# Second layer norm of the routed tokens: in-place residual sum, shared statistics buffers, groups scaled in pairs, and a new order of work on ScalarE, VectorE and TensorE

A Trainium2 kernel in raw Bass, reviewed for correctness before it was run.

## The reference

~~~python
import numpy as np
import jax
import jax.numpy as jnp
def _softmax(x, axis=-1):
    return jax.nn.softmax(x, axis=axis)
def _gelu(x):
    return jax.nn.gelu(x, approximate=True)
def _silu(x):
    return jax.nn.silu(x)
def _sigmoid(x):
    return jax.nn.sigmoid(x)
def _layernorm(x, axis=-1, eps=1e-05):
    m = jnp.mean(x, axis=axis, keepdims=True)
    v = jnp.var(x, axis=axis, keepdims=True)
    return (x - m) / jnp.sqrt(v + eps)
def _scatter_add(tgt, idx, src, axis=0):
    return tgt.at[idx].add(src)
def _segment_sum(src, seg, n):
    return jax.ops.segment_sum(src, seg, n)
kernel_name = 'mk_gps_d1_gnn_r32_007abe'
def setup_inputs(seed: int=0):
    np.random.seed(seed)
    _w = jnp.asarray
    def _rec_inputs():
        import jax
        import jax.numpy as jnp
        _gk = jax.random.key(seed)
        x = -0.0002117 + 1 * jax.random.normal(jax.random.fold_in(_gk, 1), (3125, 256), jnp.float32)
        _s = jax.random.randint(jax.random.fold_in(_gk, 2), (25000,), 0, 3125, jnp.int32)
        _d = jax.random.randint(jax.random.fold_in(_gk, 3), (25000,), 0, 3125, jnp.int32)
        _loop = jnp.arange(3125, dtype=jnp.int32)
        src = jnp.concatenate([_s, _d, _loop])
        dst = jnp.concatenate([_d, _s, _loop])
        _o = jnp.argsort(dst, stable=True)
        src = src[_o]
        dst = dst[_o]
        return (x, src, dst)
    x, src, dst = _rec_inputs()
    def _L0_gnn_setup():
        import jax, jax.numpy as jnp
        import numpy as np
        N_NODES = 3125
        N_EDGES = 100000
        D = 256
        key = jax.random.key(seed)
        ks = jax.random.split(key, 6)
        x = jax.random.normal(ks[0], (N_NODES, D), dtype=jnp.float32)
        edge_src = jax.random.randint(ks[1], (N_EDGES,), 0, N_NODES, dtype=jnp.int32)
        edge_dst = jax.random.randint(ks[2], (N_EDGES,), 0, N_NODES, dtype=jnp.int32)
        w = jnp.ones((1,), dtype=jnp.float32) * 3.0
        W1 = jax.random.normal(ks[3], (64, D), dtype=jnp.float32) * 0.05
        W2 = jax.random.normal(ks[4], (32, 64), dtype=jnp.float32) * 0.1
        W3 = jax.random.normal(ks[5], (D, 32), dtype=jnp.float32) * 0.1
        return {'x': x, 'edge_src': edge_src, 'edge_dst': edge_dst, 'w': w, 'W1': W1, 'W2': W2, 'W3': W3}
    _L0_gnn_all = _L0_gnn_setup()
    _L0_gnn_in = {k: v for k, v in _L0_gnn_all.items() if k in ('w', 'W1', 'W2', 'W3')}
    del _L0_gnn_all
    def _L0_mix_setup():
        import jax, jax.numpy as jnp
        import numpy as np
        NUM_HEADS = 8
        key = jax.random.key(seed)
        ks = jax.random.split(key, 5)
        B, N, C = (8, 512, 256)
        x = jax.random.normal(ks[0], (B, N, C), dtype=jnp.float32)
        Wq = jax.random.normal(ks[1], (C, C), dtype=jnp.float32) * 0.02
        Wkv = jax.random.normal(ks[2], (2 * C, C), dtype=jnp.float32) * 0.02
        Wproj = jax.random.normal(ks[3], (C, C), dtype=jnp.float32) * 0.02
        bproj = jnp.zeros((C,), dtype=jnp.float32)
        return {'x': x, 'Wq': Wq, 'Wkv': Wkv, 'Wproj': Wproj, 'bproj': bproj}
    _L0_mix_all = _L0_mix_setup()
    _L0_mix_in = {k: v for k, v in _L0_mix_all.items() if k in ('Wq', 'Wkv', 'Wproj', 'bproj')}
    del _L0_mix_all
    def _L0_ffn_setup():
        import jax, jax.numpy as jnp
        import numpy as np
        NUM_EXPERTS = 8
        TOP_K = 2
        B, S, D = (8, 256, 256)
        def _moe(tokens, router_w, w1, b1, w2, b2):
            N = tokens.shape[0]
            E = router_w.shape[0]
            logits = tokens.astype(jnp.float32) @ router_w.astype(jnp.float32).T
            probs = jax.nn.softmax(logits, axis=-1)
            rw, re = jax.lax.top_k(probs, TOP_K)
            if TOP_K > 1:
                rw = rw / jnp.maximum(rw.sum(-1, keepdims=True), 1e-12)
            rw = rw.astype(tokens.dtype)
            combine = jnp.zeros((N, E), tokens.dtype).at[jnp.arange(N)[:, None], re].set(rw)
            out = tokens
            for e in range(E):
                h = jax.nn.gelu(tokens @ w1[e] + b1[e], approximate=False)
                y = h @ w2[e] + b2[e]
                out = out + combine[:, e:e + 1] * y
            return out
        key = jax.random.key(seed)
        ks = jax.random.split(key, 4)
        scale = 1.0 / np.sqrt(D).astype(np.float32)
        return {'input_embeddings': jax.random.normal(ks[0], (B, S, D), jnp.float32), 'router_w': jax.random.normal(ks[1], (NUM_EXPERTS, D), jnp.float32) * scale, 'w1': jax.random.normal(ks[2], (NUM_EXPERTS, D, D), jnp.float32) * scale, 'b1': jnp.zeros((NUM_EXPERTS, D), jnp.float32), 'w2': jax.random.normal(ks[3], (NUM_EXPERTS, D, D), jnp.float32) * scale, 'b2': jnp.zeros((NUM_EXPERTS, D), jnp.float32)}
    _L0_ffn_all = _L0_ffn_setup()
    _L0_ffn_in = {k: v for k, v in _L0_ffn_all.items() if k in ('router_w', 'w1', 'b1', 'w2', 'b2')}
    del _L0_ffn_all
    return {'x': x, 'src': src, 'dst': dst, 'L0_gnn_w': _L0_gnn_in['w'], 'L0_gnn_W1': _L0_gnn_in['W1'], 'L0_gnn_W2': _L0_gnn_in['W2'], 'L0_gnn_W3': _L0_gnn_in['W3'], 'L0_mix_Wq': _L0_mix_in['Wq'], 'L0_mix_Wkv': _L0_mix_in['Wkv'], 'L0_mix_Wproj': _L0_mix_in['Wproj'], 'L0_mix_bproj': _L0_mix_in['bproj'], 'L0_ffn_router_w': _L0_ffn_in['router_w'], 'L0_ffn_w1': _L0_ffn_in['w1'], 'L0_ffn_b1': _L0_ffn_in['b1'], 'L0_ffn_w2': _L0_ffn_in['w2'], 'L0_ffn_b2': _L0_ffn_in['b2']}
def reference(x, src, dst, L0_gnn_w, L0_gnn_W1, L0_gnn_W2, L0_gnn_W3, L0_mix_Wq, L0_mix_Wkv, L0_mix_Wproj, L0_mix_bproj, L0_ffn_router_w, L0_ffn_w1, L0_ffn_b1, L0_ffn_w2, L0_ffn_b2):
    import jax
    import jax.numpy as jnp
    def _L0_gnn_ref(x, edge_src, edge_dst, w, W1, W2, W3):
        import jax, jax.numpy as jnp
        import numpy as np
        N_NODES = 3125
        N_EDGES = 100000
        D = 256
        agg = jax.ops.segment_sum(x[edge_dst], edge_src, num_segments=N_NODES)
        y = agg + w * x
        h = jax.nn.relu(jnp.einsum('nd,hd->nh', y, W1))
        h = jax.nn.relu(jnp.einsum('nh,gh->ng', h, W2))
        h = jax.nn.relu(jnp.einsum('ng,og->no', h, W3))
        return h + x
    def _L0_mix_ref(x, Wq, Wkv, Wproj, bproj):
        import jax, jax.numpy as jnp
        import numpy as np
        NUM_HEADS = 8
        B, N, C = x.shape
        h = NUM_HEADS
        d = C // h
        q = jnp.einsum('bnc,oc->bno', x, Wq).reshape(B, N, h, d).transpose(0, 2, 1, 3)
        kv = jnp.einsum('bnc,oc->bno', x, Wkv).reshape(B, N, 2, h, d)
        k = kv[:, :, 0].transpose(0, 2, 1, 3)
        v = kv[:, :, 1].transpose(0, 2, 1, 3)
        q = jax.nn.elu(q) + 1.0
        k = jax.nn.elu(k) + 1.0
        k_sum = k.sum(axis=2)
        D_inv = 1.0 / jnp.maximum(jnp.einsum('bhnd,bhd->bhn', q, k_sum), 1e-06)
        context = jnp.einsum('bhnd,bhne->bhde', k, v)
        attn = jnp.einsum('bhnd,bhde->bhne', q, context) * D_inv[..., None]
        out = attn.transpose(0, 2, 1, 3).reshape(B, N, C)
        out = jnp.einsum('bnc,oc->bno', out, Wproj) + bproj
        return out
    def _L0_ffn_ref(input_embeddings, router_w, w1, b1, w2, b2):
        import jax, jax.numpy as jnp
        import numpy as np
        NUM_EXPERTS = 8
        TOP_K = 2
        B, S, D = (8, 256, 256)
        def _moe(tokens, router_w, w1, b1, w2, b2):
            N = tokens.shape[0]
            E = router_w.shape[0]
            logits = tokens.astype(jnp.float32) @ router_w.astype(jnp.float32).T
            probs = jax.nn.softmax(logits, axis=-1)
            rw, re = jax.lax.top_k(probs, TOP_K)
            if TOP_K > 1:
                rw = rw / jnp.maximum(rw.sum(-1, keepdims=True), 1e-12)
            rw = rw.astype(tokens.dtype)
            combine = jnp.zeros((N, E), tokens.dtype).at[jnp.arange(N)[:, None], re].set(rw)
            out = tokens
            for e in range(E):
                h = jax.nn.gelu(tokens @ w1[e] + b1[e], approximate=False)
                y = h @ w2[e] + b2[e]
                out = out + combine[:, e:e + 1] * y
            return out
        b, s, d = input_embeddings.shape
        tokens = input_embeddings.reshape(b * s, d)
        return _moe(tokens, router_w, w1, b1, w2, b2).reshape(b, s, d)
    xn = _layernorm(x, axis=-1)
    x = x + _L0_gnn_ref(xn, src, dst, L0_gnn_w, L0_gnn_W1, L0_gnn_W2, L0_gnn_W3) + _L0_mix_ref(xn[None], L0_mix_Wq, L0_mix_Wkv, L0_mix_Wproj, L0_mix_bproj)[0]
    x = x + _L0_ffn_ref(_layernorm(x, axis=-1)[None], L0_ffn_router_w, L0_ffn_w1, L0_ffn_b1, L0_ffn_w2, L0_ffn_b2)[0]
    return x
_drawn_inputs = setup_inputs
def setup_inputs(seed=0):
    import zlib
    import numpy as np
    out = dict(_drawn_inputs(seed))
    spreads = {'L0_mix_bproj': (0.0, 0.1), 'L0_ffn_b1': (0.0, 0.497), 'L0_ffn_b2': (0.0, 0.336)}
    factors = {'L0_mix_Wq': 8.0, 'L0_mix_Wkv': 8.0, 'L0_mix_Wproj': 8.0}
    for name, (base, spread) in spreads.items():
        noise = np.random.default_rng([zlib.crc32(name.encode()), seed]).standard_normal(out[name].shape)
        drawn = base * np.exp(spread * noise) if base else spread * noise
        out[name] = jnp.asarray(drawn.astype(out[name].dtype))
    for name, factor in factors.items():
        out[name] = (out[name] * factor).astype(out[name].dtype)
    return out
~~~

## The kernel before

This version passed the check below.

Parts that the change does not touch are left out, as marked.

~~~python
from contextlib import ExitStack
import concourse.bass as bass
import concourse.mybir as mybir
from concourse.alu_op_type import AluOpType as ALU
F32, F16, BF16 = mybir.dt.float32, mybir.dt.float16, mybir.dt.bfloat16
F32R = mybir.dt.float32r
I32, U32 = mybir.dt.int32, mybir.dt.uint32
ACT = mybir.ActivationFunctionType
AX_X = mybir.AxisListType.X
N, D = 3125, 256
NE = 53125
TP = 125
NT = N // TP
J = 5
G = NT // J
EC = NE // TP
P = 128
H1, H2 = 64, 32
NX = 8
HD = 32
NH = D // HD
EPS = 1e-5
MAGIC = 12582912.0
CB = 2 * TP
ROW = D + 6
PART, WIDE = ROW, ROW + D
TOKEN, NEXT, W_LOW, W_HIGH, MEAN, SPAN = range(D, D + 6)
W = 5
NG = N // W
NB = NG // TP
GT = TP // W
CODE = 16384
KW = 126
BLOCKS = [(0, 4), (4, 8), (8, 12), (12, 16), (16, 20), (20, 24), (24, 25)]
NBLK = len(BLOCKS)
HALF_TILES = 12
MC = 31
ROUT = [(0, 2), (2, 7), (7, 12), (12, 17), (17, 22), (22, 25)]
NR = len(ROUT)
BEHIND = 3
EARLY_COUNTS = {21: (0,), 22: (1, 2), 23: (3, 4), 24: (5, 6)}
XB = 8
NCH = 2 * MC
CAP = 27 * TP
FRONT = 2 * TP
NULLS = MC - -(-N // P)
RR = NX * CAP + NULLS * P
NOWHERE = 65536.0
CTX0 = 128
assert CAP >= FRONT + N and FRONT >= P and CAP % TP == 0
assert NG == NB * TP and GT * W == TP and NE % TP == 0
def build(nc, a, out):
    ztab = nc.dram_tensor("ztab", (N, 3 * H1), BF16, kind="Internal").ap()
    codes = nc.dram_tensor("codes", (NE, 1), F32, kind="Internal").ap()
    xs = nc.dram_tensor("xs", (RR + (P - TP) * NT, ROW), F32, kind="Internal").ap()
    xs_next = nc.dram_tensor("xs_next", (RR, WIDE), F32, kind="Internal").ap()
    with ExitStack() as ctx:
        def sb(name, shape, dt=F32):
            return ctx.enter_context(nc.sbuf_tensor(name, shape, dt))
        def sem(name):
            return ctx.enter_context(nc.semaphore(name))
        bank = [ctx.enter_context(nc.psum_tensor(f"bank{i}", [P, 512], F32)) for i in range(8)]
# ... lines 63 to 72 left out
        class Region:
            def __init__(self, name, words):
                self.t, self.at, self.words = sb(name, [P, words]), 0, words
            def restart(self, at=0):
                self.at = at
                return self
            def take(self, rows, n, dt=F32):
                words = n if dt in (F32, I32) else (n + 1) // 2
                v = self.t[0:rows, self.at:self.at + words]
                self.at += words
                assert self.at <= self.words
                return v if dt == F32 else v.bitcast(dt)[:, 0:n]
        rows = sb("rows", [P, NT, ROW])
        xb = rows[0:TP, :, 0:D]
        r = Region("region_z", NT * H1 + NT * 3 * H1 // 2)
        z = r.take(TP, NT * H1).rearrange("p (t h) -> p t h", t=NT)
        zparts = r.take(TP, NT * 3 * H1, BF16).rearrange("p (t s h) -> p t s h", t=NT, s=3)
        r.restart()
        h2T = r.take(3 * H2, 2 * G * TP)
        r = Region("region_q", NT * 2 * TP)
# ... lines 93 to 99 left out
        adjT = r.take(P, 2 * NT * P, BF16).rearrange("p (s t n) -> p s t n", s=2, t=NT)
        r.restart(adjT_at)
        xn = r.take(TP, 4 * (D + 1)).rearrange("p (s d) -> p s d", s=4)
        xnT = r.take(P, 4 * TP).rearrange("p (s k n) -> p s k n", s=2, k=2)
        ek = r.take(TP, 2 * D).rearrange("p (s d) -> p s d", s=2)
        rk = r.take(TP, 2 * D).rearrange("p (s d) -> p s d", s=2)
        kb = r.take(TP, 2 * D).rearrange("p (s d) -> p s d", s=2)
        assert r.at <= adjT_at + NT * P
        r.restart(adjT_at - 2 - NT * P // 2)
        eq = r.take(P, 4 * TP).rearrange("p (s n) -> p s n", s=2)
        rq = r.take(P, 4 * TP).rearrange("p (s n) -> p s n", s=2)
        assert r.at <= adjT_at - 2
        r.restart()
        xch = r.take(P, XB * WIDE).rearrange("p (s d) -> p s d", s=XB)
        r.restart()
        h1T = r.take(P, (HALF_TILES + 1) * TP)
        x2 = r.take(TP, 3 * J * D).rearrange("p (s j d) -> p s j d", s=3, j=J)
        tkT = r.take(P, 4 * J * TP).rearrange("p (s k n) -> p s k n", s=2, k=2)
        xT = r.take(P, 2 * D).rearrange("p (s d) -> p s d", s=2)
        hT = r.take(P, 2 * D).rearrange("p (s d) -> p s d", s=2)
        to_row = r.take(P, NCH, I32)
        past = r.take(1, 2 * MC * NX).rearrange("p (r c x) -> p r c x", r=2, c=MC)
        passed_by = r.take(1, MC * NX).rearrange("p (c x) -> p c x", c=MC)
        expert_f, prior, first_row = (r.take(1, 2 * MC).rearrange("p (r c) -> p r c", r=2) for _ in range(3))
        need = r.take(1, MC)
        upto = r.take(1, 2 * NX * NX).rearrange("p (r x y) -> p r x y", r=2, x=NX)
        oh = r.take(TP, NT * 2 * NX, BF16).rearrange("p (t r x) -> p t r x", t=NT, r=2)
        r.restart()
        spill_rows = r.take(TP, 3 * H1, BF16).rearrange("p (s h) -> p s h", s=3)
        spill_l = r.take(TP, TP, BF16)
        spill_t = r.take(TP, NT + 1, BF16)[:, 0:NT]
        spill_dst = r.take(TP, 1, I32)
        spill_rhs = r.take(TP, N + 1, BF16)[:, 0:N]
        WROW = 4 * D + 2
# ... lines 134 to 141 left out
        below = r.take(TP, NB * (EC + 1), F16).rearrange("p (b n) -> p b n", b=NB)[:, :, 0:EC]
        r.restart()
        w_all = r.take(P, NX * WROW).rearrange("p (e f) -> p e f", e=NX)
        r = Region("region_c", 3 * WROW + 3 * D // 2 + 260)
# ... lines 146 to 148 left out
        keyf = r.take(P, NG)
        r.restart()
        keyed = r.take(P, 2 * D).rearrange("p (c d) -> p c d", c=2)
        r.restart()
        wc = r.take(P, 3 * WROW).rearrange("p (s f) -> p s f", s=3)
        b2c = r.take(P, 3 * D, BF16).rearrange("p (s f) -> p s f", s=3)
# ... lines 155 to 176 left out
        group_code = sb("group_code", [TP, NB])
        epsc = sb("epsc", [TP, 1])
        warm = sb("warm", [TP, 1])
        ones16 = sb("ones16", [P, P], BF16)
        before = sb("before", [TP, TP], BF16)
        token_of = sb("token_of", [TP, NT])
        base = sb("base", [TP, 2 * NX])
        null = sb("null", [P, WIDE])
        b2own = sb("b2own", [P, NX * D // P])
        b2left = sb("b2left", [P, NX * D // P])
# ... lines 187 to 194 left out
        mv = sb("mv", [TP, NT, 2])
        std = sb("std", [TP, NT])
        rstd = sb("rstd", [TP, NT])
        rstd1 = sb("rstd1", [TP, NT])
        shift = sb("shift", [TP, NT])
        ahead = sb("ahead", [TP, NB])
        row_f = sb("row_f", [TP, NB])
        row_i = sb("row_i", [TP, NB], I32)
        start_f = sb("start_f", [TP, NB])
        start_i = sb("start_i", [TP, NB], I32)
        held = sb("held", [TP, 1])
        unheld = sb("unheld", [P, 1])
        spill = sb("spill", [P, 1], I32)
        keys = sb("keys", [P, NG, 2], BF16)
        locs = sb("locs", [P, NG, 2], BF16)
        zr = sb("zr", [TP, J, H1])
        mout = sb("mout", [P, 2, D])
        mctx = sb("mctx", [P, 2, P])
        ksum = sb("ksum", [P, 2])
        ksum_of = sb("ksum_of", [P, 2, NH])
        den = sb("den", [TP, 2, 2 * NH])
        wide = sb("wide", [TP, 2, D])
        qn = sb("qn", [P, 2, 2 * TP])
        stats2 = sb("stats2", [TP, 2, J, 6])
        std2 = sb("std2", [TP, 2, J])
        rstd2 = sb("rstd2", [TP, 2, J])
        shift2 = sb("shift2", [TP, 2, J])
        lg = sb("lg", [TP, J, NX])
        top = sb("top", [TP, J, NX])
        top_at = sb("top_at", [TP, J, NX], U32)
        role = sb("role", [TP, J, 2])
        first = sb("first", [TP, J, 2])
        ex = sb("ex", [TP, J])
        exs = sb("exs", [TP, J])
        cum = sb("cum", [TP, 2 * NX], BF16)
        place = sb("place", [TP, J, 2 * NX])
        slot_f = sb("slot_f", [TP, J])
        slot_i = sb("slot_i", [P, NT, 1], I32)
        held_of = sb("held_of", [1, 2, NX])
        nch = sb("nch", [1, 2, NX])
        ends = sb("ends", [1, 2, NX])
        expert_i = sb("expert_i", [1, 2 * MC], I32)
# ... lines 237 to 308 left out
        def _(sp):
            def load_x(g):
                tiles = a["x"].rearrange("(g t p) d -> g p t d", p=TP, g=G)[g]
                sp.dma_start(xb[0:112, g * J:(g + 1) * J, :], tiles[0:112]).then_inc(x_in[g], 16)
                sp.dma_start(xb[112:TP, g * J:(g + 1) * J, :], tiles[112:TP]).then_inc(x_in[g], 16)
            for g in range(3):
                load_x(g)
# ... lines 316 to 359 left out
            def load_chunk(c):
                at = sp.value_load(row_of[0:1, c:c + 1], min_val=0, max_val=RR - P)
                if c >= XB:
                    sp.wait_ge(added[c % XB], c // XB * 16)
                if c < MC:
                    sp.dma_start(xch[:, c % XB, 0:ROW], xs[bass.ds(at, P), :]).then_inc(xch_in[c % XB], 16)
                else:
                    sp.wait_ge(landed, sp.value_load(need_of[0:1, c - MC:c - MC + 1], min_val=1, max_val=MC))
                    sp.dma_start(xch[:, c % XB, :], xs_next[bass.ds(at, P), :]).then_inc(xch_in[c % XB], 16)
            sp.wait_ge(table_done, 1)
            sp.wait_ge(nulls_stored, (2 + 2 * NX) * 16)
# ... lines 371 to 373 left out
            for s in range(XB):
                sp.wait_ge(added[s], len(range(s, NCH, XB)) * 16)
        @block.gpsimd
        def _(pool):
            nc.gpsimd.memset(epsc[:], EPS).then_inc(eps_set, 1)
            nc.gpsimd.memset(ident[:], 0.0).then_inc(pool_step, 1)
            nc.gpsimd.memset(same_head[:], 1.0).then_inc(pool_step, 1)
# ... lines 381 to 389 left out
            nc.gpsimd.memset(b2all[:], 0.0).then_inc(rows_set, 1)
            nc.gpsimd.memset(rows[0:TP, :, D:ROW], 0.0).then_inc(rows_set, 1)
            pool.wait_ge(pool_step, 2)
            nc.gpsimd.affine_select(out=ident[:], in_=ident[:], compare_op=ALU.not_equal, fill=1.0, base=0,
# ... lines 394 to 411 left out
            def set_tables():
# ... lines 413 to 428 left out
                pool.wait_ge(rows_set, 4)
                nc.gpsimd.tensor_copy(rows[0:TP, :, D], token_of[:]).then_inc(rows_set, 1)
            def keep(t):
                pool.wait_ge(xn_done, t + 1)
# ... lines 433 to 475 left out
            for t in range(NT):
# ... lines 477 to 482 left out
                if t == 0:
                    pool.wait_ge(mix_in, 32)
                    pool.wait_ge(xn_added, NT)
                nc.gpsimd.tensor_tensor(xb[:, t, :], xb[:, t, :], bp[:], ALU.add).then_inc(bp_added, 1)
            pool.wait_ge(spill_known, 1)
            with pool.If(pool.value_load(spill[0:1, 0:1], min_val=0, max_val=1) > 0):
# ... lines 489 to 497 left out
                    pool.wait_ge(spill_copied, c + 1)
                    pool.sem_inc(passed, 1)
                    nc.gpsimd.indirect_dma_start(
                        spill_rows.rearrange("p s h -> p (s h)"), None, ztab,
                        bass.IndirectOffsetOnAxis(spill_dst, 0)).then_inc(spill_landed, 16)
                pool.wait_ge(spill_summed, EC + 1)
            for b in range(NB):
                pool.wait_ge(rows_in[b], 16)
                pool.wait_ge(wins_landed[b], 16)
            def send(t):
                nc.gpsimd.indirect_dma_start(xs, bass.IndirectOffsetOnAxis(slot_i[:, t, 0:1], 0),
                                             rows[:, t, :], None).then_inc(sent, 16)
            pool.wait_ge(spare_rows, 16)
            for g, (lo, hi) in enumerate(ROUT):
                pool.wait_ge(tk_done, hi)
                pool.wait_ge(span_done, g + 1)
                pool.wait_ge(slot_done, g + 1)
                for t in range(lo, hi):
                    send(t)
            def hand_on(c):
                pool.wait_ge(ys_done, c + 1)
                nc.gpsimd.indirect_dma_start(xs_next, bass.IndirectOffsetOnAxis(to_row[:, c:c + 1], 0),
                                             xch[:, c % XB, :], None, bounds_check=RR - 1, oob_is_err=False
                                             ).then_inc(added[c % XB], 16)
            def write_rows(c):
                pool.wait_ge(ys_done, c + 1)
                nc.gpsimd.indirect_dma_start(out, bass.IndirectOffsetOnAxis(to_row[:, c:c + 1], 0),
                                             xch[:, c % XB, PART:WIDE], None, bounds_check=N - 1, oob_is_err=False
                                             ).then_inc(added[c % XB], 16)
            def pass_on(c):
                pool.wait_ge(added[c % XB], (c // XB + 1) * 16)
                pool.sem_inc(landed, 1)
            for c in range(MC):
# ... lines 531 to 538 left out
        def _(act):
# ... lines 540 to 542 left out
            act.wait_ge(eps_set, 1)
            nc.scalar.activation(warm[:], epsc[:], ACT.Sqrt)
            act.wait_ge(stats_done, 1)
            nc.scalar.activation(std[:, 0:J], mv[:, 0:J, 1], ACT.Sqrt, bias=epsc[:]).then_inc(std_done, 1)
            def copy_transposed(t):
                act.wait_ge(t1_ready, t + 1)
# ... lines 549 to 578 left out
            for t in range(NT):
                if t in (1, 8):
                    lo, hi = (J, 3 * J) if t == 1 else (3 * J, NT)
                    act.wait_ge(stats_done, 2 if t == 1 else 3)
                    nc.scalar.activation(std[:, lo:hi], mv[:, lo:hi, 1], ACT.Sqrt, bias=epsc[:]).then_inc(std_done, 1)
                if t + 1 < NT:
                    copy_transposed(t + 1)
# ... lines 586 to 588 left out
            for n in range(NBLK, NBLK * NT):
                if n == 2 * NBLK + 3:
                    act.wait_ge(mout_ready, 1)
                    nc.scalar.copy(mout[:].rearrange("p c d -> p (c d)"), mix_ps[:]).then_inc(mout_done, 1)
                store_chunks(n)
            act.wait_ge(agg_ready, 1)
            for j in range(2):
                nc.scalar.activation(h1T[:, j * 4 * TP:(j + 1) * 4 * TP], agg[j][:, 0:4 * TP], ACT.Relu
                                     ).then_inc(h1_done, 1)
            act.wait_ge(g2_ready, 1)
            nc.scalar.activation(h2_at(0, 3)[0:64], ps_at(m0, 0, 3)[0:64], ACT.Relu)
            nc.scalar.activation(h2_at(1, 2)[64:96], ps_at(m0, 1, 2)[64:96], ACT.Relu).then_inc(h2_act, 1)
            act.wait_ge(g2_ready, 3)
            nc.scalar.activation(h2_at(5, 9)[0:64], ps_at(h0, 0, 4)[0:64], ACT.Relu)
            nc.scalar.activation(h2_at(5, 9, 2)[64:96], ps_at(h0, 0, 4, 2)[64:96], ACT.Relu).then_inc(h2_act, 1)
            def token_scale(g):
                lo, hi = ROUT[g]
                act.wait_ge(var2_done, g + 1)
                if g >= 2:
                    act.wait_ge(shift2_done, g - 1)
                nc.scalar.activation(std2[:, g % 2, 0:hi - lo], rows[0:TP, lo:hi, SPAN], ACT.Sqrt, bias=epsc[:]
                                     ).then_inc(std2_done, 1)
                act.wait_ge(std2_done, g + 1)
                nc.scalar.activation(rows[0:TP, lo:hi, SPAN], std2[:, g % 2, 0:hi - lo], ACT.Identity,
                                     bias=ones[:, 0:1]).then_inc(span_done, 1)
            def normalize_tokens(g):
                lo, hi = ROUT[g]
                act.wait_ge(shift2_done, g + 1)
                for j in range(hi - lo):
                    nc.scalar.activation(xb[:, lo + j, :], x2[:, g % 3, j, :], ACT.Identity,
                                         scale=rstd2[:, g % 2, j:j + 1], bias=shift2[:, g % 2, j:j + 1]).then_inc(tk_done, 1)
            def copy_tokens(g):
                n = ROUT[g][1] - ROUT[g][0]
                wide = min(n, 4) * TP
                if g >= 2:
                    act.wait_ge(lg_ready, g - 1)
                act.wait_ge(t3_ready, g + 1)
                for k, ps in enumerate((m0, m1)):
                    nc.scalar.copy(tkT[:, g % 2, k, 0:wide], ps[:, 0:wide]).then_inc(tkT_done, 1)
                if n == J:
                    nc.scalar.copy(tkT[:, g % 2, :, 4 * TP:5 * TP], h0[:, 0:CB].rearrange("p (k n) -> p k n", k=2)
                                   ).then_inc(tkT_done, 1)
            token_scale(0)
            normalize_tokens(0)
            copy_tokens(0)
            token_scale(1)
            for g in range(NR):
                n = ROUT[g][1] - ROUT[g][0]
                if g + 1 < NR:
                    normalize_tokens(g + 1)
                act.wait_ge(diff_done, g + 1)
                nc.scalar.activation(ex[:, 0:n], ex[:, 0:n], ACT.Exp).then_inc(ex_done, 1)
                if g + 1 < NR:
                    copy_tokens(g + 1)
                if g + 2 < NR:
                    token_scale(g + 2)
            def copy_x(c):
                act.wait_ge(xt_ready, c + 1)
                if c >= 2:
                    act.wait_ge(hid_ready, c - 1)
                nc.scalar.copy(xT[:, c % 2, :], xt_ps[c % 2][:, 0:D]).then_inc(xT_done, 1)
            def gelu(c):
                act.wait_ge(hid_ready, c + 1)
                act.wait_ge(w_copied, c + 1)
                if c >= 2:
                    act.wait_ge(y_ready, c - 1)
                for f in range(2):
                    last = nc.scalar.activation(hT[:, c % 2, f * P:(f + 1) * P], hid_ps[c % 2][:, f * P:(f + 1) * P],
                                                ACT.Gelu, bias=wc[:, c % 3, 4 * D + f:4 * D + f + 1])
                last.then_inc(gelu_done, 1)
            def restore(c):
                s = c % XB
                nc.scalar.activation(xch[:, s, PART:WIDE], xch[:, s, 0:D], ACT.Identity,
                                     scale=xch[:, s, SPAN:SPAN + 1], bias=xch[:, s, MEAN:MEAN + 1]).then_inc(restored, 1)
            nc.scalar.activation(warm[:], epsc[:], ACT.Gelu)
            copy_x(0)
            for c in range(NCH):
# ... lines 666 to 668 left out
                if c < MC:
                    act.wait_ge(xch_in[c % XB], (c // XB + 1) * 16)
                    restore(c)
        @block.vector
        def _(dve):
# ... lines 674 to 678 left out
            def moments(t0, t1, first):
                for t in range(t0, t1):
                    if t % J == 0:
                        dve.wait_ge(x_in[t // J], 32)
                    last = nc.vector.bn_stats(stats[:, t, :], xb[:, t, :])
                link(last)
                for t in range(first, t1):
# ... lines 686 to 846 left out
            def invert(t):
# ... lines 848 to 854 left out
                link(nc.vector.tensor_scalar(den[:, 0, heads], den_ps, 1e-6, None, ALU.max))
                nc.vector.reciprocal(den[:, 1, heads], den[:, 0, heads]).then_inc(den_inv, 1)
            dve.wait_ge(ctx_ready, 1)
            nc.vector.memset(ksum_of[:], 0.0)
# ... lines 859 to 899 left out
            with dve.If(dve.value_load(spill[0:1, 0:1], min_val=0, max_val=1) > 0):
# ... lines 901 to 913 left out
                dve.wait_ge(spill_summed, EC)
            def relu(to, got):
                return nc.vector.tensor_scalar(to, got, 0.0, None, ALU.max)
            dve.wait_ge(agg_ready, 1)
            relu(h1T[:, 2 * 4 * TP:3 * 4 * TP], agg[2][:, 0:4 * TP])
            relu(h1T[0:H1, 3 * 4 * TP:3 * 4 * TP + TP], lg_ps[0:H1, 0:TP]).then_inc(h1_dve, 1)
            mix_add(NT - 1)
            dve.wait_ge(g2_ready, 2)
            relu(h2_at(3, 5)[0:64], ps_at(m1, 0, 2)[0:64])
            relu(h2_at(3, 4)[64:96], ps_at(m1, 0, 1)[64:96])
            relu(h2_at(9, 10)[64:96], ps_at(m1, 2, 3)[64:96]).then_inc(h2_dve, 1)
            dve.wait_ge(g2_ready, 4)
            relu(h2_at(9, 10)[0:64], ps_at(h1, 0, 1)[0:64]).then_inc(h2_dve, 1)
            def chain(ins):
                link(ins)
            def add_graph(g):
                lo, hi = ROUT[g]
                if g >= 3:
                    dve.wait_ge(tk_done, ROUT[g - 3][1])
                dve.wait_ge(g3_ready, hi)
                for j in range(min(3, hi - lo)):
                    both = hi - lo > j + 3
                    end = j + 4 if both else j + 1
                    got = (y0, y1, spare)[j][0:TP, 0:(1 + both) * D].rearrange("p (j d) -> p j d", d=D)
                    nc.vector.scalar_tensor_tensor(x2[:, g % 3, j:end:3, :], got, 0.0, xb[:, lo + j:lo + end:3, :],
                                                   ALU.max, ALU.add).then_inc(x2_done, 1 + both)
                known = lo
                for t in sorted(range(lo, hi), key=lambda t: ((t - lo) % 3, t)):
                    if t - lo < 3:
                        known += 2 if t + 3 < hi else 1
                        dve.wait_ge(x2_done, known)
                    nc.vector.bn_stats(stats2[:, g % 2, t - lo, :], x2[:, g % 3, t - lo, :]).then_inc(stats2_done, 1)
                dve.wait_ge(stats2_done, hi)
                for j in range(hi - lo):
                    last = nc.vector.bn_aggr(rows[0:TP, lo + j, MEAN:SPAN + 1], stats2[:, g % 2, j, :])
                last.then_inc(var2_done, 1)
            def scale(g):
                lo, hi = ROUT[g]
                n = hi - lo
                dve.wait_ge(std2_done, g + 1)
                if g >= 2:
                    dve.wait_ge(tk_done, ROUT[g - 2][1])
                chain(nc.vector.reciprocal(rstd2[:, g % 2, 0:n], std2[:, g % 2, 0:n]))
                nc.vector.scalar_tensor_tensor(shift2[:, g % 2, 0:n], rows[0:TP, lo:hi, MEAN], -1.0, rstd2[:, g % 2, 0:n],
                                               ALU.mult, ALU.mult).then_inc(shift2_done, 1)
            def choose(g):
                lo, hi = ROUT[g]
                n = hi - lo
                dve.wait_ge(lg_ready, g + 1)
                nc.vector.tensor_copy(lg[:, 0:n, :].rearrange("p j x -> p (j x)"), lg_ps[0:TP, 0:n * NX]
                                      ).then_inc(lg_read, 1)
                dve.wait_ge(lg_read, g + 1)
                for j in range(n):
                    last = nc.vector.max(top[:, j, :], lg[:, j, :])
                chain(last)
                for j in range(n):
                    last = nc.vector.max_index(top_at[:, j, :], top[:, j, :], lg[:, j, :])
                last.then_inc(top_done, 1)
                nc.vector.tensor_tensor(ex[:, 0:n], top[:, 0:n, 1], top[:, 0:n, 0], ALU.subtract).then_inc(diff_done, 1)
                dve.wait_ge(top_done, g + 1)
                for r2, (order, pick) in enumerate(((ALU.is_lt, ALU.min), (ALU.is_gt, ALU.max))):
                    nc.vector.tensor_tensor(first[:, 0:n, r2], top_at[:, 0:n, 0], top_at[:, 0:n, 1], order)
                    last = nc.vector.tensor_tensor(role[:, 0:n, r2], top_at[:, 0:n, 0], top_at[:, 0:n, 1], pick)
                chain(last)
                for r2 in range(2):
                    last = nc.vector.tensor_tensor(oh[:, lo:hi, r2, :], iota_x[:, 0:n, :],
                                                   role[:, 0:n, r2:r2 + 1].to_broadcast([TP, n, NX]), ALU.is_equal)
                last.then_inc(oh_done, 1)
            def of_both(per_token, n):
                return per_token[:, 0:n].rearrange("p (n a) -> p n a", a=1).to_broadcast([TP, n, 2])
            def weigh(g):
                lo, hi = ROUT[g]
                n = hi - lo
                dve.wait_ge(ex_done, g + 1)
                nc.vector.tensor_tensor(first[:, 0:n, :], first[:, 0:n, :], of_both(ex, n), ALU.max)
                chain(nc.vector.tensor_scalar(exs[:, 0:n], ex[:, 0:n], 1.0, None, ALU.add))
                chain(nc.vector.reciprocal(exs[:, 0:n], exs[:, 0:n]))
                nc.vector.tensor_tensor(rows[0:TP, lo:hi, W_LOW:W_HIGH + 1], first[:, 0:n, :], of_both(exs, n), ALU.mult)
                dve.wait_ge(pos_ready, g + 1)
                nc.vector.tensor_tensor(place[:, 0:n, :], pos_from(lo, hi).rearrange("p (j n) -> p j n", n=2 * NX),
                                        oh[:, lo:hi].rearrange("p j r x -> p j (r x)"), ALU.mult).then_inc(pos_read, 1)
                dve.wait_ge(pos_read, g + 1)
                nc.vector.tensor_reduce(slot_f[:, 0:n], place[:, 0:n, 0:NX], AX_X, ALU.add).then_inc(slot_known, 1)
                nc.vector.tensor_reduce(rows[0:TP, lo:hi, NEXT], place[:, 0:n, NX:2 * NX], AX_X, ALU.add)
                dve.wait_ge(slot_known, g + 1)
                nc.vector.tensor_copy(slot_i[0:TP, lo:hi, 0], slot_f[:, 0:n]).then_inc(slot_done, 1)
            dve.wait_ge(rows_set, 6)
            nc.vector.tensor_scalar(cum[:], base[:], 1.0 / TP, None, ALU.mult).then_inc(cum_done, 1)
            add_graph(0)
            scale(0)
            add_graph(1)
            for g in range(NR):
                if g + 1 < NR:
                    scale(g + 1)
                choose(g)
                if g + 2 < NR:
                    add_graph(g + 2)
                weigh(g)
            nc.vector.tensor_scalar(up_to[:], e_diff[:], 0.0, None, ALU.is_ge)
            dve.wait_ge(pos_ready, NR)
            counts = pos_from(NT, NT + 1)[0:1, :].rearrange("p (r x) -> p r x", r=2)
            nc.vector.tensor_copy(list_row[:, :, 0:NX], counts)
            chain(nc.vector.tensor_tensor(held_of[:], counts, base[0:1, :].rearrange("p (r x) -> p r x", r=2),
                                          ALU.subtract))
            chain(nc.vector.tensor_scalar(nch[:], held_of[:], 1.0 / P, (P - 1.0) / P - 0.5 + 0.25 / P, ALU.mult, ALU.add))
            chain(nc.vector.tensor_scalar(nch[:], nch[:], MAGIC, -MAGIC, ALU.add, ALU.add))
            for r2 in range(2):
                last = nc.vector.tensor_tensor(upto[:, r2, :, :], up_to[:], nch[:, r2:r2 + 1, :].to_broadcast([1, NX, NX]),
                                               ALU.mult)
            chain(last)
            chain(nc.vector.tensor_reduce(ends[:], upto[:], AX_X, ALU.add))
            for r2 in range(2):
                last = nc.vector.tensor_tensor(past[:, r2, :, :], ends[:, r2:r2 + 1, :].to_broadcast([1, MC, NX]),
                                               chunk_of[:].rearrange("p (c a) -> p c a", a=1).to_broadcast([1, MC, NX]),
                                               ALU.is_le)
            chain(last)
            nc.vector.tensor_tensor(passed_by, past[:, 1, :, :], ends[:, 0:1, :].to_broadcast([1, MC, NX]), ALU.mult)
            chain(nc.vector.tensor_reduce(expert_f[:], past[:], AX_X, ALU.add))
            chain(nc.vector.tensor_reduce(need[:], passed_by, AX_X, ALU.max))
            nc.vector.tensor_scalar(need_of[:], need[:], 1.0, None, ALU.max)
            chain(nc.vector.scalar_tensor_tensor(list_row[:, :, 0:NX], ends[:], -float(P), list_row[:, :, 0:NX],
                                                 ALU.mult, ALU.add))
            chain(nc.vector.tensor_tensor(to_next[:], list_row[:, :, 1:NX + 1], list_row[:, :, 0:NX], ALU.subtract))
            for r2 in range(2):
                last = nc.vector.tensor_tensor(past[:, r2, :, :], past[:, r2, :, :],
                                               to_next[:, r2:r2 + 1, :].to_broadcast([1, MC, NX]), ALU.mult)
            chain(last)
            chain(nc.vector.tensor_reduce(prior[:], past[:], AX_X, ALU.add))
            for r2 in range(2):
                last = nc.vector.scalar_tensor_tensor(first_row[:, r2, :], prior[:, r2, :], list_row[:, r2, 0:1],
                                                      chunk_row[:], ALU.add, ALU.add)
            chain(last)
            nc.vector.tensor_copy(row_of[:], first_row[:].rearrange("p r c -> p (r c)"))
            nc.vector.tensor_scalar(expert_i[:], expert_f[:].rearrange("p r c -> p (r c)"), NX - 1.0, None, ALU.min
# ... lines 1048 to 1058 left out
            def weigh_rows(c):
# ... lines 1060 to 1065 left out
                nc.vector.scalar_tensor_tensor(xch[:, s, PART:WIDE], y_ps[c % 2][:, 0:D], xch[:, s, weight:weight + 1],
                                               xch[:, s, PART:WIDE], ALU.mult, ALU.add).then_inc(ys_done, 1)
            copy_weights(0)
            copy_weights(1)
            for c in range(NCH):
                if c + 2 < NCH:
                    copy_weights(c + 2)
                dve.wait_ge(xch_in[c % XB], (c // XB + 1) * 16)
                weigh_rows(c)
        @block.tensor
        def _(pe):
# ... lines 1077 to 1285 left out
            graph2(h1, range(22, 24), 9)
            def graph3(g):
                lo, hi = ROUT[g]
                pe.wait_ge(h2_act, 1 if g < 3 else 2)
                if g >= 2:
                    pe.wait_ge(h2_dve, 1 if g < NR - 1 else 2)
                if g >= 1:
                    pe.wait_ge(x2_done, lo)
# ... lines 1294 to 1297 left out
            def transpose_tokens(g):
# ... lines 1299 to 1302 left out
                else:
                    pe.wait_ge(tkT_done, copies_to(g))
                pe.wait_ge(tk_done, hi)
                for j in range(hi - lo):
                    for k in range(2):
                        ps = (m0, m1)[k][:, j * TP:(j + 1) * TP] if j < 4 else h0[:, k * TP:(k + 1) * TP]
                        last = nc.tensor.transpose(ps, xb[:, lo + j, k * P:(k + 1) * P], ident[0:TP, 0:TP])
                last.then_inc(t3_ready, 1)
            def logits(g):
# ... lines 1312 to 1314 left out
                else:
                    pe.wait_ge(lg_read, g)
                for j in range(ROUT[g][1] - ROUT[g][0]):
                    for k in range(2):
                        last = nc.tensor.matmul(lg_ps[0:TP, j * NX:(j + 1) * NX], tkT[:, g % 2, k, j * TP:(j + 1) * TP],
                                                rw[:, k, :], start=(k == 0), stop=(k == 1))
                last.then_inc(lg_ready, 1)
            def positions(g):
                lo, hi = ROUT[g]
                n = 2 * NX
                pe.wait_ge(oh_done, g + 1)
# ... lines 1326 to 1330 left out
                                     ones16[0:TP, 0:TP], later, start=False, stop=(t == NT - 1), skip_group_check=True)
                nc.tensor.matmul(pos_from(lo, hi), before[:], oh[:, lo:hi].rearrange("p j r x -> p (j r x)"),
                                 start=False, stop=True, skip_group_check=True).then_inc(pos_ready, 1)
            graph3(0)
            keep_clock(lg_ps, 7)
            graph3(1)
            keep_clock(lg_ps, 7)
            transpose_tokens(0)
            pe.wait_ge(cum_done, 1)
            nc.tensor.matmul(pos_from(0, NT + 1).rearrange("p (j n) -> p j n", n=2 * NX), ones16[0:TP, 0:TP],
                             cum[:].rearrange("p (a n) -> p a n", a=1).to_broadcast([TP, NT + 1, 2 * NX]),
                             start=True, stop=False, skip_group_check=True)
            keep_clock(lg_ps, 4)
            logits(0)
            for g in range(NR):
                if g + 2 < NR:
                    graph3(g + 2)
                if g + 1 < NR:
                    pe.wait_ge(tkT_done, copies_to(g + 1))
                    keep_clock(m0, 8)
                    transpose_tokens(g + 1)
                positions(g)
                if g + 1 < NR:
                    pe.wait_ge(lg_read, g + 1)
                    keep_clock(lg_ps, 3)
                    logits(g + 1)
            def turn_rows(c):
                pe.wait_ge(xch_in[c % XB], (c // XB + 1) * 16)
                if c >= 2:
                    pe.wait_ge(xT_done, c - 1)
                for k in range(2):
                    last = nc.tensor.transpose(xt_ps[c % 2][:, k * P:(k + 1) * P], xch[:, c % XB, k * P:(k + 1) * P],
                                               ident[:])
                last.then_inc(xt_ready, 1)
            def first_layer(c):
                pe.wait_ge(xT_done, c + 1)
                pe.wait_ge(w_copied, c + 1)
                if c >= 2:
# ... lines 1369 to 1375 left out
            def second_layer(c):
# ... lines 1377 to 1383 left out
                last.then_inc(y_ready, 1)
            pe.wait_ge(tkT_done, copies_to(NR))
            keep_clock(m0, 22)
            pe.wait_ge(pos_read, NR)
            pe.wait_ge(x2_done, NT)
            pe.wait_ge(table_done, 1)
# ... lines 1390 to 1399 left out
def kernel(**inputs):
# ... lines 1401 to 1414 left out
    a = {k: nc.dram_tensor(f"in_{k}", v.shape, mybir.dt.from_np(v.dtype), kind="ExternalInput").ap()
         for k, v in arrays.items()}
    out = nc.dram_tensor("out", (N, D), F32, kind="ExternalOutput").ap()
# ... lines 1418 to 1421 left out
~~~

## The change

The residual sum before the second layer norm no longer gets its own triple buffer: it is formed in place in `xb` and normalized in place there. The per-tile `std`, `rstd` and `shift` arrays of the first norm are used again instead of small double buffers. Groups 2 and 3, and groups 4 and 5, share one square root, one reciprocal and one shift, so ScalarE changes between `Sqrt` and `Exp` less often. VectorE and TensorE are reordered so that both groups of a pair have their statistics before the shared step.

~~~diff
--- before.py
+++ after.py
@@ -36,8 +36,9 @@
 HALF_TILES = 12
 MC = 31
 ROUT = [(0, 2), (2, 7), (7, 12), (12, 17), (17, 22), (22, 25)]
 NR = len(ROUT)
+TOGETHER = [(0,), (1,), (2, 3), (4, 5)]
 BEHIND = 3
 EARLY_COUNTS = {21: (0,), 22: (1, 2), 23: (3, 4), 24: (5, 6)}
 XB = 8
 NCH = 2 * MC
@@ -112,9 +113,9 @@
         r.restart()
         xch = r.take(P, XB * WIDE).rearrange("p (s d) -> p s d", s=XB)
         r.restart()
         h1T = r.take(P, (HALF_TILES + 1) * TP)
-        x2 = r.take(TP, 3 * J * D).rearrange("p (s j d) -> p s j d", s=3, j=J)
+        r.restart(XB * WIDE)
         tkT = r.take(P, 4 * J * TP).rearrange("p (s k n) -> p s k n", s=2, k=2)
         xT = r.take(P, 2 * D).rearrange("p (s d) -> p s d", s=2)
         hT = r.take(P, 2 * D).rearrange("p (s d) -> p s d", s=2)
         to_row = r.take(P, NCH, I32)
@@ -215,11 +216,8 @@
         den = sb("den", [TP, 2, 2 * NH])
         wide = sb("wide", [TP, 2, D])
         qn = sb("qn", [P, 2, 2 * TP])
         stats2 = sb("stats2", [TP, 2, J, 6])
-        std2 = sb("std2", [TP, 2, J])
-        rstd2 = sb("rstd2", [TP, 2, J])
-        shift2 = sb("shift2", [TP, 2, J])
         lg = sb("lg", [TP, J, NX])
         top = sb("top", [TP, J, NX])
         top_at = sb("top_at", [TP, J, NX], U32)
         role = sb("role", [TP, J, 2])
@@ -509,9 +507,9 @@
                                              rows[:, t, :], None).then_inc(sent, 16)
             pool.wait_ge(spare_rows, 16)
             for g, (lo, hi) in enumerate(ROUT):
                 pool.wait_ge(tk_done, hi)
-                pool.wait_ge(span_done, g + 1)
+                pool.wait_ge(span_done, [g in part for part in TOGETHER].index(True) + 1)
                 pool.wait_ge(slot_done, g + 1)
                 for t in range(lo, hi):
                     send(t)
             def hand_on(c):
@@ -600,24 +598,22 @@
             nc.scalar.activation(h2_at(1, 2)[64:96], ps_at(m0, 1, 2)[64:96], ACT.Relu).then_inc(h2_act, 1)
             act.wait_ge(g2_ready, 3)
             nc.scalar.activation(h2_at(5, 9)[0:64], ps_at(h0, 0, 4)[0:64], ACT.Relu)
             nc.scalar.activation(h2_at(5, 9, 2)[64:96], ps_at(h0, 0, 4, 2)[64:96], ACT.Relu).then_inc(h2_act, 1)
-            def token_scale(g):
-                lo, hi = ROUT[g]
-                act.wait_ge(var2_done, g + 1)
-                if g >= 2:
-                    act.wait_ge(shift2_done, g - 1)
-                nc.scalar.activation(std2[:, g % 2, 0:hi - lo], rows[0:TP, lo:hi, SPAN], ACT.Sqrt, bias=epsc[:]
-                                     ).then_inc(std2_done, 1)
-                act.wait_ge(std2_done, g + 1)
-                nc.scalar.activation(rows[0:TP, lo:hi, SPAN], std2[:, g % 2, 0:hi - lo], ACT.Identity,
+            def token_scale(i):
+                lo, hi = ROUT[TOGETHER[i][0]][0], ROUT[TOGETHER[i][-1]][1]
+                act.wait_ge(var2_done, TOGETHER[i][-1] + 1)
+                nc.scalar.activation(std[:, lo:hi], rows[0:TP, lo:hi, SPAN], ACT.Sqrt, bias=epsc[:]).then_inc(std2_done, 1)
+                act.wait_ge(std2_done, i + 1)
+                nc.scalar.activation(rows[0:TP, lo:hi, SPAN], std[:, lo:hi], ACT.Identity,
                                      bias=ones[:, 0:1]).then_inc(span_done, 1)
             def normalize_tokens(g):
                 lo, hi = ROUT[g]
-                act.wait_ge(shift2_done, g + 1)
+                act.wait_ge(shift2_done, [g in part for part in TOGETHER].index(True) + 1)
                 for j in range(hi - lo):
-                    nc.scalar.activation(xb[:, lo + j, :], x2[:, g % 3, j, :], ACT.Identity,
-                                         scale=rstd2[:, g % 2, j:j + 1], bias=shift2[:, g % 2, j:j + 1]).then_inc(tk_done, 1)
+                    t = lo + j
+                    nc.scalar.activation(xb[:, t, :], xb[:, t, :], ACT.Identity, scale=rstd[:, t:t + 1],
+                                         bias=shift[:, t:t + 1]).then_inc(tk_done, 1)
             def copy_tokens(g):
                 n = ROUT[g][1] - ROUT[g][0]
                 wide = min(n, 4) * TP
                 if g >= 2:
@@ -639,10 +635,10 @@
                 act.wait_ge(diff_done, g + 1)
                 nc.scalar.activation(ex[:, 0:n], ex[:, 0:n], ACT.Exp).then_inc(ex_done, 1)
                 if g + 1 < NR:
                     copy_tokens(g + 1)
-                if g + 2 < NR:
-                    token_scale(g + 2)
+                if g in (0, 2):
+                    token_scale(2 + g // 2)
             def copy_x(c):
                 act.wait_ge(xt_ready, c + 1)
                 if c >= 2:
                     act.wait_ge(hid_ready, c - 1)
@@ -927,35 +923,30 @@
             def chain(ins):
                 link(ins)
             def add_graph(g):
                 lo, hi = ROUT[g]
-                if g >= 3:
-                    dve.wait_ge(tk_done, ROUT[g - 3][1])
                 dve.wait_ge(g3_ready, hi)
                 for j in range(min(3, hi - lo)):
                     both = hi - lo > j + 3
                     end = j + 4 if both else j + 1
                     got = (y0, y1, spare)[j][0:TP, 0:(1 + both) * D].rearrange("p (j d) -> p j d", d=D)
-                    nc.vector.scalar_tensor_tensor(x2[:, g % 3, j:end:3, :], got, 0.0, xb[:, lo + j:lo + end:3, :],
+                    nc.vector.scalar_tensor_tensor(xb[:, lo + j:lo + end:3, :], got, 0.0, xb[:, lo + j:lo + end:3, :],
                                                    ALU.max, ALU.add).then_inc(x2_done, 1 + both)
                 known = lo
                 for t in sorted(range(lo, hi), key=lambda t: ((t - lo) % 3, t)):
                     if t - lo < 3:
                         known += 2 if t + 3 < hi else 1
                         dve.wait_ge(x2_done, known)
-                    nc.vector.bn_stats(stats2[:, g % 2, t - lo, :], x2[:, g % 3, t - lo, :]).then_inc(stats2_done, 1)
+                    nc.vector.bn_stats(stats2[:, g % 2, t - lo, :], xb[:, t, :]).then_inc(stats2_done, 1)
                 dve.wait_ge(stats2_done, hi)
                 for j in range(hi - lo):
                     last = nc.vector.bn_aggr(rows[0:TP, lo + j, MEAN:SPAN + 1], stats2[:, g % 2, j, :])
                 last.then_inc(var2_done, 1)
-            def scale(g):
-                lo, hi = ROUT[g]
-                n = hi - lo
-                dve.wait_ge(std2_done, g + 1)
-                if g >= 2:
-                    dve.wait_ge(tk_done, ROUT[g - 2][1])
-                chain(nc.vector.reciprocal(rstd2[:, g % 2, 0:n], std2[:, g % 2, 0:n]))
-                nc.vector.scalar_tensor_tensor(shift2[:, g % 2, 0:n], rows[0:TP, lo:hi, MEAN], -1.0, rstd2[:, g % 2, 0:n],
+            def scale(i):
+                lo, hi = ROUT[TOGETHER[i][0]][0], ROUT[TOGETHER[i][-1]][1]
+                dve.wait_ge(std2_done, i + 1)
+                chain(nc.vector.reciprocal(rstd[:, lo:hi], std[:, lo:hi]))
+                nc.vector.scalar_tensor_tensor(shift[:, lo:hi], rows[0:TP, lo:hi, MEAN], -1.0, rstd[:, lo:hi],
                                                ALU.mult, ALU.mult).then_inc(shift2_done, 1)
             def choose(g):
                 lo, hi = ROUT[g]
                 n = hi - lo
@@ -1001,14 +992,25 @@
             nc.vector.tensor_scalar(cum[:], base[:], 1.0 / TP, None, ALU.mult).then_inc(cum_done, 1)
             add_graph(0)
             scale(0)
             add_graph(1)
-            for g in range(NR):
-                if g + 1 < NR:
-                    scale(g + 1)
+            scale(1)
+            choose(0)
+            add_graph(2)
+            weigh(0)
+            add_graph(3)
+            choose(1)
+            scale(2)
+            weigh(1)
+            choose(2)
+            add_graph(4)
+            weigh(2)
+            add_graph(5)
+            choose(3)
+            scale(3)
+            weigh(3)
+            for g in (4, 5):
                 choose(g)
-                if g + 2 < NR:
-                    add_graph(g + 2)
                 weigh(g)
             nc.vector.tensor_scalar(up_to[:], e_diff[:], 0.0, None, ALU.is_ge)
             dve.wait_ge(pos_ready, NR)
             counts = pos_from(NT, NT + 1)[0:1, :].rearrange("p (r x) -> p r x", r=2)
@@ -1342,15 +1344,17 @@
                              start=True, stop=False, skip_group_check=True)
             keep_clock(lg_ps, 4)
             logits(0)
             for g in range(NR):
-                if g + 2 < NR:
+                if g in (0, 2):
                     graph3(g + 2)
                 if g + 1 < NR:
                     pe.wait_ge(tkT_done, copies_to(g + 1))
                     keep_clock(m0, 8)
                     transpose_tokens(g + 1)
                 positions(g)
+                if g in (0, 2):
+                    graph3(g + 3)
                 if g + 1 < NR:
                     pe.wait_ge(lg_read, g + 1)
                     keep_clock(lg_ps, 3)
                     logits(g + 1)
~~~

## The check

The check is the build for the chip, then a run in the instruction-level simulator with its race detector on. The run must end, and the outputs must be finite and agree with the reference within bounds. The ways it can end:

A. it passes
B. a data race: two accesses to the same memory (SBUF, PSUM or DRAM) that nothing orders, a PSUM bank conflict among them
C. a semaphore race: a wait that different increments can meet, or an increment or clear that is not ordered with a wait and can change what the wait sees
D. deadlock or hang: instructions wait on each other for ever, whether the build finds the cycle, the simulator stops, or the run times out
E. NaN or inf turns up in an output or on the way
F. wrong values: finite, but they differ from the reference by more than the check allows
G. a read of memory that was never written or still holds another tile's data, or an access out of bounds
H. the build refuses the kernel: no space, an operand or instruction that the hardware rules do not allow, or a check of the builder such as low-precision accumulation
I. the chip stops the program with an error

## The review, before the run

**Deadlock, the largest risk.** The shared steps need later groups earlier, so the three queues were walked together.
- ScalarE at g=0 runs `normalize_tokens(1)`, exp 0, `copy_tokens(1)`, then `token_scale(2)`, which waits for `var2_done` >= 4.
- VectorE reaches 4 after `add_graph(3)`. Before that come `choose(0)`, `add_graph(2)` and `weigh(0)`. `weigh(0)` needs `ex_done` 1, which ScalarE gives before it blocks, and `pos_ready` 1.
- TensorE runs `graph3(2)`, `transpose_tokens(1)`, `positions(0)`, `graph3(3)`, `logits(1)`. `graph3(3)` waits for `x2_done` >= 12, which `add_graph(2)` gives without `weigh(0)`. `g3_ready` then reaches 17.
- `choose(1)` needs `logits(1)`, whose `tkT` copy precedes `token_scale(2)`. `scale(2)` raises `shift2_done` to 3. That frees `normalize_tokens(2)`, then exp 1, then `weigh(1)`.
- The second pair mirrors this. `graph3(4)` needs `x2_done` 17, and `graph3(5)` needs 22 from `add_graph(4)`. `token_scale(3)` needs `var2_done` 6, from `add_graph(5)`. `choose(3)` needs `logits(3)`, whose copy precedes `token_scale(3)`. `weigh(3)` follows `scale(3)`, as it must, since exp 3 sits behind `normalize_tokens(4)`.

No cycle was found.

**Counts.** `std2_done`, `shift2_done` and `span_done` now end at 4. Their visible waits use `i + 1` or the index of the part plus 1: groups 0 to 5 wait for 1, 2, 3, 3, 4, 4. `var2_done`, `stats2_done`, `x2_done` and `tk_done` still rise in group order, because `add_graph` and `normalize_tokens` still run 0 to 5.

**`xb` in place.** VectorE reads and writes the same access pattern `xb[:, lo + j:lo + end:3, :]`. It already read these bytes here, so the order after the bias add and `mix_add` was already needed. `bn_stats` waits on `x2_done`. ScalarE overwrites a tile only after `shift2_done`, which follows `bn_aggr` for every group of the part. TensorE and the sends wait on `tk_done`. Concurrent accesses fall on different tiles.

**`std`, `rstd`, `shift`.** Each tile has its own column, so dropping the reuse waits is sound within this phase. Against the first norm, `std` is rewritten only after `var2_done`, late in VectorE's queue. GpSimd waits `xn_added` at NT before any bias add, and those adds should precede `mix_add` on VectorE, so older readers of `shift` should be finished. ScalarE's own older writes of `std` precede its `std2_done`.

**Single buffers.** `ex` and `first` need `weigh(g)` before `choose(g+1)`. The written-out sequence keeps that for every g. `stats2` alternates by `g % 2`, and reuse comes after its `bn_aggr`, behind the `x2_done` wait in `add_graph`.

**Region layout.** `h1T` occupies words 0 to 1625 and `xch` 0 to 4144. `tkT` now runs from 4144 to 6644, `xT` to 7156 and `hT` to 7668. `oh` takes 8819 to 9019. None of these overlap `xch` or each other, and the old layout ended at 10340, so space is no problem. One area written earlier than before is the one now holding `oh`, formerly `hT` and `to_row`. Any adjacency data there should be dead after `agg_ready`, which VectorE awaits first.

**PSUM.** `graph3` still waits `x2_done` >= `lo` before writing `y0`, `y1` and `spare` again. The move past `positions` puts no new reader on those banks. `lg_ps`, `m0`, `m1` and `h0` keep their waits.

**Reads and numerics.** `token_scale` reads `SPAN` only after both groups of a pair were aggregated. `scale` reads `MEAN`, a different column from the one ScalarE rewrites. The arithmetic is unchanged.

**Shapes.** Slices of 10 and 8 columns match on both sides.

**Least trust:** the reuse of `rstd` and `shift` together with the shifted region, because their earliest users are in lines left out. The kernel's visible semaphores order them.

Chances: A 87%, B 5%, C 1%, D 3%, E 0.5%, F 1.5%, G 1%, H 0.5%, I 0.5%.

Forecast: A.

## The result

The version passed the check. It also gave the right result on a Trainium2 chip.

## An earlier try

An earlier version of this change failed with a data race:

~~~text
RaceCondition: Single-core race (core 0)
WRITE(region_a) without proper synchronization with prior op WRITE(region_a) which is Activation instruction #425, but this WRITE is only synchronized with Activation instructions through #421.
Prior Instruction I-3008 : ACT TensorCopy wait:S[hid_ready]>=7 out=[dt.float32@region_a_set+4125:[[12752, 128], [1, 256]]] in=[dt.float32@bank0_set:[[512, 128], [1, 256]]]  update:S[xT_done]++1
Current Instruction I-3015 : ACT Activation wait:S[xch_in7]>=16 out=[dt.float32@region_a_set+3888:[[12752, 128], [1, 256]]] in=[dt.float32@region_a_set+3626:[[12752, 128], [1, 256]], dt.float32@region_a_set+3886:[[12752, 128], [1, 1]], dt.float32@region_a_set+3887:[[12752, 128], [1, 1]], 0] func=ActivationFunctionType.Identity  update:S[restored]++1
~~~

From that version to this one:

~~~diff
--- before.py
+++ after.py
@@ -108,18 +108,19 @@
         assert r.at <= adjT_at + NT * P
         r.restart(adjT_at - 2 - NT * P // 2)
         eq = r.take(P, 4 * TP).rearrange("p (s n) -> p s n", s=2)
         rq = r.take(P, 4 * TP).rearrange("p (s n) -> p s n", s=2)
         assert r.at <= adjT_at - 2
         r.restart()
         xch = r.take(P, XB * WIDE).rearrange("p (s d) -> p s d", s=XB)
         r.restart()
         h1T = r.take(P, (HALF_TILES + 1) * TP)
+        r.restart(XB * WIDE)
         tkT = r.take(P, 4 * J * TP).rearrange("p (s k n) -> p s k n", s=2, k=2)
         xT = r.take(P, 2 * D).rearrange("p (s d) -> p s d", s=2)
         hT = r.take(P, 2 * D).rearrange("p (s d) -> p s d", s=2)
         to_row = r.take(P, NCH, I32)
         past = r.take(1, 2 * MC * NX).rearrange("p (r c x) -> p r c x", r=2, c=MC)
         passed_by = r.take(1, MC * NX).rearrange("p (c x) -> p c x", c=MC)
         expert_f, prior, first_row = (r.take(1, 2 * MC).rearrange("p (r c) -> p r c", r=2) for _ in range(3))
         need = r.take(1, MC)
         upto = r.take(1, 2 * NX * NX).rearrange("p (r x y) -> p r x y", r=2, x=NX)
~~~

## Which parts matter

Each of these was run through the same check:

- the change without its part at lines 219 to 513 (from `std2 = sb("std2", [TP, 2, J])`) of the kernel before: deadlocked ("DeadlockException: Deadlock detected! / simulate(): machine quiescent with 15 timeline(s) still parked — deadlock: /   core 0 I-1820: parked on SemWait { wait: SyncWait { sync_type: semaphore, id: 222, ant_name: Some("span_done"), wait_mode: sem_ge_imm, wait_value: Some(5), wait_reg: None }, receive_overhead_ns: 8 }")

## Why

**The space that `x2` used to leave.** `WIDE` is 6 + 256 + 256 = 518, so `xch` with eight slots covers words 0 to 4144 of `region_a`. In the kernel before, `h1T` ended at 1625 and `x2` filled 1625 to 5465. Everything after it was therefore clear of `xch` without any line saying so.

With `x2` gone, `r.restart(XB * WIDE)` does that job. `tkT` starts at 4144, `xT` at 6644 and `hT` at 7156.

The earlier try lacks only that line. There `tkT` runs from 1625 to 4125, so `xT` starts at 4125, 19 words before the end of the last slot of `xch`. The race report names those words:
- One write goes to `region_a_set+4125`, 256 wide, and waits for `hid_ready` >= 7. In `copy_x` the wait is `c - 1`, so this is c = 8 and slot 0 of `xT`.
- The other goes to `+3888`, 256 wide, ending at 4144, and waits for `xch_in7` >= 16. That is `restore(7)`.

Both run on ScalarE. The detector still reported them, because the second was synchronized only through instruction #421 and the first is #425. A wait alone would hardly have cured it: the two buffers must hold different data at the same time (not run).

**The count of `span_done`.** `token_scale` is now called four times, for parts 0 to 3, and each call raises `span_done` once. GpSimd's send loop still has six trips. Its wait is `[g in part for part in TOGETHER].index(True) + 1`, which gives 1, 2, 3, 3, 4, 4.

The run without this part kept `pool.wait_ge(span_done, g + 1)`, and it deadlocked on `span_done` with `wait_value: Some(5)`. The waiter is GpSimd at g = 4, in the send loop. The only raiser in the printed code is `token_scale` on ScalarE, whose last call is `token_scale(3)` in the trip g = 2. No later instruction raises the semaphore, so this is a missing increment and not a cycle. The same part also removes the old small buffers, which nothing uses any more; keeping them should not matter.

**The order of the queues.** `token_scale(2)` waits for `var2_done` >= 4, which `add_graph(3)` gives. On VectorE `add_graph(3)` stands before `scale(2)`, and `scale(2)` stands before `weigh(1)`.
- With `scale(2)` ahead of `add_graph(3)`, VectorE would wait for `std2_done` 3 while ScalarE waited for VectorE's later `add_graph(3)` (not run).
- With `weigh(1)` ahead of `scale(2)`, VectorE would wait for `ex_done` 2. That exp stands behind `normalize_tokens(2)`, which needs `shift2_done` 3 from the later `scale(2)` (not run).
- On TensorE, `graph3(3)` stands in trip 0, before `transpose_tokens(2)` in trip 1. Put after it, the transposes would need `tk_done` 12, which depends through the shared scale on `graph3(3)` itself (not run).

**The in-place sum.** `add_graph` reads and writes the same pattern of `xb`, and `bn_stats` waits on `x2_done`. ScalarE normalizes a tile only after `shift2_done`, which follows the statistics of the whole part. The transposes and sends wait on `tk_done`. The old wait on `tk_done` of group g - 3 guarded a slot of `x2`; `x2` and its slots are gone now.

**What stays open.** The first norm's last readers of `std`, `rstd` and `shift` are in lines left out. The passing run, with its race detector on, shows that they are ordered, but not by which line. The order of the queues was not tested by leaving it out.

## On a chip

The version also gave the right result on a Trainium2 chip, so the simulator's pass is not the only evidence. A right result does not test every possible timing: the Trainium skill's page "VectorE: DVE Perf Modes" states that a read after a write on that same engine can return stale data without a semaphore, so for such orders the argument rests on the semaphore waits, the `chain` links and the race detector.

## The review in hindsight

The forecast was right. Two of its steps bear on places that the runs show mattered.

The first is the count: the part totals "end at 4" and "groups 0 to 5 wait for 1, 2, 3, 3, 4, 4". The run with the old `span_done` wait hung at exactly 5.

The second is the layout in words: "`tkT` now runs from 4144 to 6644, `xT` to 7156", checked against `xch` at 0 to 4144. The earlier try put `xT` at 4125. The review also placed the shifted region among the places of least trust.

One real weakness is the closing sentence "The kernel's visible semaphores order them". For `shift` the review had only written that the bias adds "should precede `mix_add`", and the lines in question are left out. That was an inference stated as a finding. The pass shows that these accesses are ordered, but not that visible lines order them.

## What to carry to other kernels

When a buffer is removed from a region handed out by a moving offset, recompute the start of every later view in words and compare it with each other layout of the same region. The removed buffer may have been the only thing keeping two live views apart. When groups are merged so that a semaphore rises fewer times, recount every waiter on every engine, including loops that still run once per original group. Two overlapping writes on one engine can still be reported as a race when no semaphore orders them.
